# Semaphore consolidation in the cross-attention loop: accumulator-zero signal folded into the mix counter, and the value-drain synchronisation trimmed

A Trainium2 kernel in raw Bass, reviewed for correctness before it was run.

## The reference

~~~python
import numpy as np
import jax
import jax.numpy as jnp
def _softmax(x, axis=-1):
    return jax.nn.softmax(x, axis=axis)
def _gelu(x):
    return jax.nn.gelu(x, approximate=True)
def _silu(x):
    return jax.nn.silu(x)
def _sigmoid(x):
    return jax.nn.sigmoid(x)
def _layernorm(x, axis=-1, eps=1e-05):
    m = jnp.mean(x, axis=axis, keepdims=True)
    v = jnp.var(x, axis=axis, keepdims=True)
    return (x - m) / jnp.sqrt(v + eps)
def _scatter_add(tgt, idx, src, axis=0):
    return tgt.at[idx].add(src)
def _segment_sum(src, seg, n):
    return jax.ops.segment_sum(src, seg, n)
kernel_name = 'mk_perceiver_d1_seqx_r2_e82a37'
def setup_inputs(seed: int=0):
    np.random.seed(seed)
    _w = jnp.asarray
    def _rec_inputs():
        import jax
        import jax.numpy as jnp
        _rk = jax.random.key(seed)
        x = -0.0002928 + 1 * jax.random.normal(jax.random.fold_in(_rk, 1), (2, 128, 512), jnp.float32)
        _lenS = 128 - jax.random.randint(jax.random.fold_in(_rk, 7), (2,), 0, max(1, 128 // 4) + 1, jnp.int32)
        _lenS2 = 2048 - jax.random.randint(jax.random.fold_in(_rk, 8), (2,), 0, max(1, 2048 // 4) + 1, jnp.int32)
        _ctx_1024P = jax.random.normal(jax.random.fold_in(_rk, 11), (2, 16, 512), jnp.float32)
        _ctx_1024c = jax.random.dirichlet(jax.random.fold_in(_rk, 511), 0.3 * jnp.ones((16,), jnp.float32), (2, 2048))
        _ctx_1024t = jnp.einsum('bsk,bkd->bsd', _ctx_1024c, _ctx_1024P)
        _ctx_1024t = _ctx_1024t * jax.lax.rsqrt(jnp.mean(jnp.square(_ctx_1024t)) + 1e-12) * 0.953939
        ctx_1024 = -1.39393e-06 + 0.999914 * (_ctx_1024t + 0.3 * jax.random.normal(jax.random.fold_in(_rk, 611), (2, 2048, 512), jnp.float32))
        return (x, ctx_1024)
    x, ctx_1024 = _rec_inputs()
    def _L0_xattn_setup():
        import jax, jax.numpy as jnp
        import numpy as np
        import math
        B, T, E, H = (2, 1024, 512, 16)
        D = E // H
        key = jax.random.key(seed)
        ks = jax.random.split(key, 8)
        s = 1.0 / math.sqrt(E)
        return {'input': jax.random.normal(ks[0], (B, T, E), jnp.float32), 'encoded_features': jax.random.normal(ks[1], (B, T, E), jnp.float32), 'Wq': jax.random.normal(ks[2], (E, E), jnp.float32) * s, 'bq': jnp.zeros((E,), jnp.float32), 'Wkv': jax.random.normal(ks[3], (E, 2 * E), jnp.float32) * s, 'bkv': jnp.zeros((2 * E,), jnp.float32), 'Wo': jax.random.normal(ks[4], (E, E), jnp.float32) * s, 'bo': jnp.zeros((E,), jnp.float32)}
    _L0_xattn_all = _L0_xattn_setup()
    _L0_xattn_in = {k: v for k, v in _L0_xattn_all.items() if k in ('Wq', 'bq', 'Wkv', 'bkv', 'Wo', 'bo')}
    del _L0_xattn_all
    def _L0_attn_setup():
        import jax, jax.numpy as jnp
        import numpy as np
        HEADS = 16
        LOCAL_HEADS = 4
        DIM = 512
        DH = DIM // HEADS
        WINDOW = 128
        BLINDSPOT = 64
        def _look_around(x, buckets):
            pad_cfg = ((0, 0), (1, 0)) + ((0, 0),) * (x.ndim - 2)
            pv = -1.0 if jnp.issubdtype(x.dtype, jnp.floating) else -1
            p = jnp.pad(x, pad_cfg, constant_values=pv)
            return jnp.concatenate([p[:, :buckets], p[:, 1:buckets + 1]], axis=2)
        def _local_attn(q, k, v):
            b, lh, t, e = q.shape
            bm = b * lh
            buckets = t // WINDOW
            bq = q.reshape(bm, buckets, WINDOW, e)
            bk = k.reshape(bm, buckets, WINDOW, e)
            bv = v.reshape(bm, buckets, WINDOW, e)
            bk2 = _look_around(bk, buckets)
            bv2 = _look_around(bv, buckets)
            ticker = jnp.arange(t, dtype=jnp.int32).reshape(1, buckets, WINDOW)
            bq_k = _look_around(ticker, buckets)
            dots = jnp.einsum('buie,buje->buij', bq, bk2) * e ** (-0.5)
            mask_value = -jnp.finfo(dots.dtype).max
            causal_mask = ticker[:, :, :, None] < bq_k[:, :, None, :]
            pad_mask = bq_k[:, :, None, :] == -1
            dots = jnp.where(causal_mask | pad_mask, mask_value, dots)
            attn = jax.nn.softmax(dots, axis=-1)
            out = jnp.einsum('buij,buje->buie', attn, bv2)
            return out.reshape(b, lh, t, e)
        def _causal_linear_attn(q, k, v):
            b, h, n, e = q.shape
            u = n // BLINDSPOT
            q = jax.nn.softmax(q, axis=-1)
            k = jax.nn.elu(k) + 1.0
            bq = q.reshape(b, h, u, BLINDSPOT, e)
            bk = k.reshape(b, h, u, BLINDSPOT, e)
            bv = v.reshape(b, h, u, BLINDSPOT, e)
            bk_cumsum = jnp.cumsum(bk.sum(axis=-2), axis=-2)
            ctx = jnp.einsum('bhund,bhune->bhude', bk, bv)
            ctx = jnp.cumsum(ctx, axis=2)
            ctx = ctx / (bk_cumsum[..., None] + 1e-06)
            ctx = jnp.pad(ctx, ((0, 0), (0, 0), (1, 0), (0, 0), (0, 0)))[:, :, :u]
            attn = jnp.einsum('bhund,bhude->bhune', bq, ctx)
            return attn.reshape(b, h, n, e)
        key = jax.random.key(seed)
        ks = jax.random.split(key, 6)
        s = 1.0 / np.sqrt(DIM)
        x = jax.random.normal(ks[0], (4, 4096, DIM), dtype=jnp.float32)
        Wq = jax.random.normal(ks[1], (DIM, DIM), dtype=jnp.float32) * s
        Wk = jax.random.normal(ks[2], (DIM, DIM), dtype=jnp.float32) * s
        Wv = jax.random.normal(ks[3], (DIM, DIM), dtype=jnp.float32) * s
        Wo = jax.random.normal(ks[4], (DIM, DIM), dtype=jnp.float32) * s
        bo = jax.random.normal(ks[5], (DIM,), dtype=jnp.float32) * 0.01
        return {'x': x, 'Wq': Wq, 'Wk': Wk, 'Wv': Wv, 'Wo': Wo, 'bo': bo}
    _L0_attn_all = _L0_attn_setup()
    _L0_attn_in = {k: v for k, v in _L0_attn_all.items() if k in ('Wq', 'Wk', 'Wv', 'Wo', 'bo')}
    del _L0_attn_all
    def _L0_ffn_setup():
        import jax, jax.numpy as jnp
        import numpy as np
        BLOCK_SIZE = 32
        FP6_E2M3_MAX = 7.5
        def _build_fp6_e2m3_grid():
            vals = set()
            for bits in range(64):
                s = bits >> 5 & 1
                e = bits >> 3 & 3
                m = bits & 7
                v = m / 8.0 if e == 0 else (1.0 + m / 8.0) * 2.0 ** (e - 1)
                vals.add(-v if s else v)
            return np.array(sorted(vals), dtype=np.float32)
        _GRID = jnp.asarray(_build_fp6_e2m3_grid())
        def _nearest_on_grid(x, grid):
            idx = jnp.clip(jnp.searchsorted(grid, x), 0, grid.shape[0] - 1)
            idx_lo = jnp.maximum(idx - 1, 0)
            v_hi = grid[idx]
            v_lo = grid[idx_lo]
            return jnp.where(jnp.abs(x - v_lo) <= jnp.abs(x - v_hi), v_lo, v_hi)
        def _mx_quantize(t, eps=1e-30):
            rows, K = t.shape
            blocks = t.reshape(rows, K // BLOCK_SIZE, BLOCK_SIZE)
            scales = jnp.maximum(jnp.max(jnp.abs(blocks), axis=-1) / FP6_E2M3_MAX, eps)
            q = _nearest_on_grid(blocks / scales[..., None], _GRID)
            return (q, scales)
        key = jax.random.key(seed)
        k1, k2, k3 = jax.random.split(key, 3)
        x = jax.random.normal(k1, (8, 4096, 512), dtype=jnp.float32)
        weight = jax.random.normal(k2, (512, 512), dtype=jnp.float32) * 0.02
        bias = jax.random.normal(k3, (512,), dtype=jnp.float32) * 0.02
        return {'x': x, 'weight': weight, 'bias': bias}
    _L0_ffn_all = _L0_ffn_setup()
    _L0_ffn_in = {k: v for k, v in _L0_ffn_all.items() if k in ('weight', 'bias')}
    del _L0_ffn_all
    return {'x': x, 'ctx_1024': ctx_1024, 'L0_xattn_Wq': _L0_xattn_in['Wq'], 'L0_xattn_bq': _L0_xattn_in['bq'], 'L0_xattn_Wkv': _L0_xattn_in['Wkv'], 'L0_xattn_bkv': _L0_xattn_in['bkv'], 'L0_xattn_Wo': _L0_xattn_in['Wo'], 'L0_xattn_bo': _L0_xattn_in['bo'], 'L0_attn_Wq': _L0_attn_in['Wq'], 'L0_attn_Wk': _L0_attn_in['Wk'], 'L0_attn_Wv': _L0_attn_in['Wv'], 'L0_attn_Wo': _L0_attn_in['Wo'], 'L0_attn_bo': _L0_attn_in['bo'], 'L0_ffn_weight': _L0_ffn_in['weight'], 'L0_ffn_bias': _L0_ffn_in['bias']}
def reference(x, ctx_1024, L0_xattn_Wq, L0_xattn_bq, L0_xattn_Wkv, L0_xattn_bkv, L0_xattn_Wo, L0_xattn_bo, L0_attn_Wq, L0_attn_Wk, L0_attn_Wv, L0_attn_Wo, L0_attn_bo, L0_ffn_weight, L0_ffn_bias):
    import jax
    import jax.numpy as jnp
    def _L0_xattn_ref(input, encoded_features, Wq, bq, Wkv, bkv, Wo, bo):
        import jax, jax.numpy as jnp
        import numpy as np
        import math
        B, T, E, H = (2, 1024, 512, 16)
        D = E // H
        b, tq, _ = input.shape
        tk = encoded_features.shape[1]
        q = (input @ Wq + bq).reshape(b, tq, H, D).transpose(0, 2, 1, 3)
        kv = (encoded_features @ Wkv + bkv).reshape(b, tk, 2, H, D).transpose(2, 0, 3, 1, 4)
        k, v = (kv[0], kv[1])
        scores = jnp.einsum('bhqd,bhkd->bhqk', q, k) / math.sqrt(D)
        attn = jax.nn.softmax(scores, axis=2)
        out = jnp.einsum('bhqk,bhkd->bhqd', attn, v)
        out = out.transpose(0, 2, 1, 3).reshape(b, tq, H * D)
        return out @ Wo + bo
    def _L0_attn_ref(x, Wq, Wk, Wv, Wo, bo):
        import jax, jax.numpy as jnp
        import numpy as np
        HEADS = 16
        LOCAL_HEADS = 4
        DIM = 512
        DH = DIM // HEADS
        WINDOW = 128
        BLINDSPOT = 64
        def _look_around(x, buckets):
            pad_cfg = ((0, 0), (1, 0)) + ((0, 0),) * (x.ndim - 2)
            pv = -1.0 if jnp.issubdtype(x.dtype, jnp.floating) else -1
            p = jnp.pad(x, pad_cfg, constant_values=pv)
            return jnp.concatenate([p[:, :buckets], p[:, 1:buckets + 1]], axis=2)
        def _local_attn(q, k, v):
            b, lh, t, e = q.shape
            bm = b * lh
            buckets = t // WINDOW
            bq = q.reshape(bm, buckets, WINDOW, e)
            bk = k.reshape(bm, buckets, WINDOW, e)
            bv = v.reshape(bm, buckets, WINDOW, e)
            bk2 = _look_around(bk, buckets)
            bv2 = _look_around(bv, buckets)
            ticker = jnp.arange(t, dtype=jnp.int32).reshape(1, buckets, WINDOW)
            bq_k = _look_around(ticker, buckets)
            dots = jnp.einsum('buie,buje->buij', bq, bk2) * e ** (-0.5)
            mask_value = -jnp.finfo(dots.dtype).max
            causal_mask = ticker[:, :, :, None] < bq_k[:, :, None, :]
            pad_mask = bq_k[:, :, None, :] == -1
            dots = jnp.where(causal_mask | pad_mask, mask_value, dots)
            attn = jax.nn.softmax(dots, axis=-1)
            out = jnp.einsum('buij,buje->buie', attn, bv2)
            return out.reshape(b, lh, t, e)
        def _causal_linear_attn(q, k, v):
            b, h, n, e = q.shape
            u = n // BLINDSPOT
            q = jax.nn.softmax(q, axis=-1)
            k = jax.nn.elu(k) + 1.0
            bq = q.reshape(b, h, u, BLINDSPOT, e)
            bk = k.reshape(b, h, u, BLINDSPOT, e)
            bv = v.reshape(b, h, u, BLINDSPOT, e)
            bk_cumsum = jnp.cumsum(bk.sum(axis=-2), axis=-2)
            ctx = jnp.einsum('bhund,bhune->bhude', bk, bv)
            ctx = jnp.cumsum(ctx, axis=2)
            ctx = ctx / (bk_cumsum[..., None] + 1e-06)
            ctx = jnp.pad(ctx, ((0, 0), (0, 0), (1, 0), (0, 0), (0, 0)))[:, :, :u]
            attn = jnp.einsum('bhund,bhude->bhune', bq, ctx)
            return attn.reshape(b, h, n, e)
        b, t, dim = x.shape
        q = x @ Wq
        k = x @ Wk
        v = x @ Wv
        mh = lambda z: z.reshape(b, t, HEADS, DH).transpose(0, 2, 1, 3)
        q, k, v = (mh(q), mh(k), mh(v))
        lq, gq = (q[:, :LOCAL_HEADS], q[:, LOCAL_HEADS:])
        lk, gk = (k[:, :LOCAL_HEADS], k[:, LOCAL_HEADS:])
        lv, gv = (v[:, :LOCAL_HEADS], v[:, LOCAL_HEADS:])
        local_out = _local_attn(lq, lk, lv)
        global_out = _causal_linear_attn(gq, gk, gv)
        attn = jnp.concatenate([local_out, global_out], axis=1)
        attn = attn.transpose(0, 2, 1, 3).reshape(b, t, dim)
        return attn @ Wo + bo
    def _L0_ffn_ref(x, weight, bias):
        import jax, jax.numpy as jnp
        import numpy as np
        BLOCK_SIZE = 32
        FP6_E2M3_MAX = 7.5
        def _build_fp6_e2m3_grid():
            vals = set()
            for bits in range(64):
                s = bits >> 5 & 1
                e = bits >> 3 & 3
                m = bits & 7
                v = m / 8.0 if e == 0 else (1.0 + m / 8.0) * 2.0 ** (e - 1)
                vals.add(-v if s else v)
            return np.array(sorted(vals), dtype=np.float32)
        _GRID = jnp.asarray(_build_fp6_e2m3_grid())
        def _nearest_on_grid(x, grid):
            idx = jnp.clip(jnp.searchsorted(grid, x), 0, grid.shape[0] - 1)
            idx_lo = jnp.maximum(idx - 1, 0)
            v_hi = grid[idx]
            v_lo = grid[idx_lo]
            return jnp.where(jnp.abs(x - v_lo) <= jnp.abs(x - v_hi), v_lo, v_hi)
        def _mx_quantize(t, eps=1e-30):
            rows, K = t.shape
            blocks = t.reshape(rows, K // BLOCK_SIZE, BLOCK_SIZE)
            scales = jnp.maximum(jnp.max(jnp.abs(blocks), axis=-1) / FP6_E2M3_MAX, eps)
            q = _nearest_on_grid(blocks / scales[..., None], _GRID)
            return (q, scales)
        batch_shape = x.shape[:-1]
        in_features = x.shape[-1]
        x2 = x.astype(jnp.float32).reshape(-1, in_features)
        w2 = weight.astype(jnp.float32)
        xq, xs = _mx_quantize(x2)
        wq, ws = _mx_quantize(w2)
        xd = (xq * xs[..., None]).reshape(x2.shape)
        wd = (wq * ws[..., None]).reshape(w2.shape)
        out = xd @ wd.T + bias
        return out.reshape(*batch_shape, -1)
    x = x + _L0_xattn_ref(_layernorm(x, axis=-1), ctx_1024, L0_xattn_Wq, L0_xattn_bq, L0_xattn_Wkv, L0_xattn_bkv, L0_xattn_Wo, L0_xattn_bo)
    x = x + _L0_attn_ref(_layernorm(x, axis=-1), L0_attn_Wq, L0_attn_Wk, L0_attn_Wv, L0_attn_Wo, L0_attn_bo)
    x = x + _L0_ffn_ref(_layernorm(x, axis=-1), L0_ffn_weight, L0_ffn_bias)
    return x
_drawn_inputs = setup_inputs
def setup_inputs(seed=0):
    import zlib
    import numpy as np
    out = dict(_drawn_inputs(seed))
    spreads = {'L0_xattn_bq': (0.0, 2.0), 'L0_xattn_bkv': (0.0, 0.1), 'L0_xattn_bo': (0.0, 0.779)}
    factors = {'L0_attn_Wq': 8.0, 'L0_attn_Wk': 8.0, 'L0_attn_bo': 54.507, 'L0_ffn_bias': 28.231}
    for name, (base, spread) in spreads.items():
        noise = np.random.default_rng([zlib.crc32(name.encode()), seed]).standard_normal(out[name].shape)
        drawn = base * np.exp(spread * noise) if base else spread * noise
        out[name] = jnp.asarray(drawn.astype(out[name].dtype))
    for name, factor in factors.items():
        out[name] = (out[name] * factor).astype(out[name].dtype)
    return out
~~~

## The kernel before

This version passed the check below.

Parts that the change does not touch are left out, as marked.

~~~python
import numpy as np
import concourse.bass as bass
from concourse import mybir
from contextlib import ExitStack
F32 = mybir.dt.float32
F32R = mybir.dt.float32r
I32 = mybir.dt.int32
ALU = mybir.AluOpType
ACT = mybir.ActivationFunctionType
AX = mybir.AxisListType
P = 128
B, TQ, E = 2, 128, 512
TK = 2048
H, D = 16, 32
C = E // P
HG = P // D
UK = 512
UT = UK // P
PAIRS = TK // UK
UNITS = B * PAIRS
SLOTS = UT * C
QSCALE = float(D) ** -0.5
LN_EPS = 1e-5
LH = 4
GG = C - 1
HALF = 64
GW = GG * P
NEG = -3.0e38
QB = 32
FP6_MAX = 7.5
ROUND = 1.5 * 2.0 ** 20
PIECES = {0: ("K", 0), 1: None, 2: ("K", 1), 3: None,
          4: ("K", 2), 5: ("T", 0), 6: ("K", 3), 7: ("T", 1), 8: ("V", 0), 9: ("T", 2),
          10: ("V", 1), 11: ("T", 3), 12: ("V", 2), 13: None, 14: ("V", 3), 15: None}
PER_UNIT = 12
HI_PER_UNIT = 8
PRO_PIECES = 16
PRO_HI = 12
def pieces_of(first_slot, last_slot, transposes, done):
    number, split = done
    out = {}
    for s in range(first_slot, last_slot):
        piece = PIECES[s]
        if piece is None or (piece[0] == "T" and not transposes):
            continue
        out[s] = (piece[0], piece[1], number, split)
        number += 1
        split += piece[0] != "V"
    return out
HEAD = pieces_of(0, C, True, (0, 0))
REST = pieces_of(C, SLOTS, True, (2, 2))
REST_NO_T = pieces_of(C, SLOTS, False, (2, 2))
T_END = REST[11][2] + 1
LAST_PIECES = 2 + len(REST_NO_T)
QUANT_STEPS = 2
QUANT_SLOTS = {(UNITS - 2 + (n // SLOTS), n % SLOTS): QUANT_STEPS * (n - C) for n in range(C, 2 * SLOTS)}
WEIGHT_T_SLOTS = {(UNITS - 1, 4): 0, (UNITS - 1, 5): 1, (UNITS - 1, 9): 2, (UNITS - 1, 15): 3}
def at(u, per_unit, base):
    return base if u is None else u * (2 * per_unit) + base
def c_ring(n):
    return n % 2
def flat3(a):
    return a.rearrange("p a b -> p (a b)")
def flat4(t):
    return t[:].rearrange("p a b c -> p (a b c)").bitcast(F32)
TAIL_SIGNALS = (
# ... lines 67 to 106 left out
T_END = REST[11][2] + 1
LAST_PIECES = 2 + len(REST_NO_T)
QUANT_STEPS = 2
QUANT_SLOTS = {(UNITS - 2 + (n // SLOTS), n % SLOTS): QUANT_STEPS * (n - C) for n in range(C, 2 * SLOTS)}
WEIGHT_T_SLOTS = {(UNITS - 1, 4): 0, (UNITS - 1, 5): 1, (UNITS - 1, 9): 2, (UNITS - 1, 15): 3}
def at(u, per_unit, base):
    return base if u is None else u * (2 * per_unit) + base
def c_ring(n):
    return n % 2
def flat3(a):
    return a.rearrange("p a b -> p (a b)")
def flat4(t):
    return t[:].rearrange("p a b c -> p (a b c)").bitcast(F32)
TAIL_SIGNALS = (
# ... lines 121 to 160 left out
T_END = REST[11][2] + 1
LAST_PIECES = 2 + len(REST_NO_T)
QUANT_STEPS = 2
QUANT_SLOTS = {(UNITS - 2 + (n // SLOTS), n % SLOTS): QUANT_STEPS * (n - C) for n in range(C, 2 * SLOTS)}
WEIGHT_T_SLOTS = {(UNITS - 1, 4): 0, (UNITS - 1, 5): 1, (UNITS - 1, 9): 2, (UNITS - 1, 15): 3}
# ... lines 166 to 173 left out
TAIL_SIGNALS = (
# ... lines 175 to 214 left out
T_END = REST[11][2] + 1
LAST_PIECES = 2 + len(REST_NO_T)
QUANT_STEPS = 2
QUANT_SLOTS = {(UNITS - 2 + (n // SLOTS), n % SLOTS): QUANT_STEPS * (n - C) for n in range(C, 2 * SLOTS)}
WEIGHT_T_SLOTS = {(UNITS - 1, 4): 0, (UNITS - 1, 5): 1, (UNITS - 1, 9): 2, (UNITS - 1, 15): 3}
# ... lines 220 to 227 left out
TAIL_SIGNALS = (
# ... lines 229 to 268 left out
T_END = REST[11][2] + 1
LAST_PIECES = 2 + len(REST_NO_T)
QUANT_STEPS = 2
QUANT_SLOTS = {(UNITS - 2 + (n // SLOTS), n % SLOTS): QUANT_STEPS * (n - C) for n in range(C, 2 * SLOTS)}
WEIGHT_T_SLOTS = {(UNITS - 1, 4): 0, (UNITS - 1, 5): 1, (UNITS - 1, 9): 2, (UNITS - 1, 15): 3}
# ... lines 274 to 281 left out
TAIL_SIGNALS = (
# ... lines 283 to 322 left out
def perceiver_block(nc, x, ctx_in, xWq, xbq, xWkv, xbkv, xWo, xbo, aWq, aWk, aWv, aWo, abo, fW, fb, out):
    cx = ExitStack()
    with cx:
        def sb(name, shape, dt=F32):
            return cx.enter_context(nc.sbuf_tensor(name, shape, dt))
        def pb(name):
            return cx.enter_context(nc.psum_tensor(name, [P, 512], F32))
        def sem(name):
            return cx.enter_context(nc.semaphore(name))
# ... lines 332 to 400 left out
        var_first = sem("var_first")
        rstd_first = sem("rstd_first")
        xn_ready = sem("xn_ready")
        xT_done = sem("xT_done")
        xT_out = sem("xT_out")
        bq_ready = sem("bq_ready")
        q_done = sem("q_done")
        q_out = sem("q_out")
        q_split = sem("q_split")
        q_ready = sem("q_ready")
        w_hi = sem("w_hi")
        w_ready = sem("w_ready")
        att_zero = sem("att_zero")
        piece = sem("piece")
        hi = sem("hi")
        drained = sem("drained")
        scored = sem("scored")
        maxed = sem("maxed")
        exped = sem("exped")
        summed = sem("summed")
        scaled = sem("scaled")
        mixed = sem("mixed")
        dve_step = sem("dve_step")
        done = {n: sem(n) for n in TAIL_SIGNALS}
        ctx_rows = ctx_in.rearrange("b (i p t) e -> i b p t e", p=P, t=UT)
# ... lines 426 to 429 left out
        def _(sp):
            sp.dma_start(xt[:], x.rearrange("b p e -> p b e")).then_inc(x_loaded, 16)
            sp.dma_start(raw[:], ctx_rows[0, 0]).then_inc(ctx_loaded, 16)
            sp.dma_start(wq, weight(xWq)).then_inc(wq_loaded, 16)
            for n, row in enumerate((xbkv[E:2 * E], xbo, abo, fb)):
                sp.dma_start(bias_rows[:, n], row.partition_broadcast(P)).then_inc(rows_loaded, 16)
            sp.wait_ge(piece, C)
            sp.dma_start(raw[:], ctx_rows[0, 1]).then_inc(ctx_loaded, 16)
            sp.dma_start(wo[:], weight(xWo)).then_inc(wo_loaded, 16)
            sp.wait_ge(piece, 3 * C)
            sp.dma_start(raw[:], ctx_rows[1, 0]).then_inc(ctx_loaded, 16)
            sp.wait_ge(piece, PRO_PIECES + T_END)
            sp.dma_start(raw[:], ctx_rows[1, 1]).then_inc(ctx_loaded, 16)
            with sp.Fori(2, PAIRS) as i:
                for b in range(B):
                    sp.wait_ge(piece, i * (2 * PER_UNIT) + (PRO_PIECES + PER_UNIT * (b - 3) + T_END))
                    sp.dma_start(raw[:], ctx_rows[bass.ds(i, 1), b].rearrange("o p t e -> (o p) t e")
                                 ).then_inc(ctx_loaded, 16)
            sp.wait_ge(piece, PRO_PIECES + PER_UNIT * (UNITS - 3) + T_END)
            sp.dma_start(raw[:], weight(fW)).then_inc(fw_loaded, 16)
            sp.wait_ge(done["w_T"], C)
            sp.dma_start(aWq_sb[:], weight(aWq)).then_inc(aw_loaded["q"], 16)
            sp.wait_ge(mixed, UT * UNITS)
            sp.dma_start(aWk_sb, weight(aWk)).then_inc(aw_loaded["k"], 16)
            sp.dma_start(aWv_sb, weight(aWv)).then_inc(aw_loaded["v"], 16)
            sp.dma_start(aWo_sb, weight(aWo)).then_inc(aw_loaded["o"], 16)
            for b in range(B):
                sp.wait_ge(done["final"], b + 1)
                sp.dma_start(out[b], xt[:, b]).then_inc(done["stored"], 16)
            sp.wait_ge(done["stored"], 16 * B)
        @block.gpsimd
        def _(pool):
            nc.gpsimd.memset(ident[:], 0.0).then_inc(consts, 1)
            nc.gpsimd.memset(minus_half[:], -0.5).then_inc(consts, 1)
            nc.gpsimd.memset(causal[:], 0.0).then_inc(consts, 1)
            nc.gpsimd.memset(blocks[:], 1.0).then_inc(consts, 1)
            pool.wait_ge(consts, 4)
            nc.gpsimd.affine_select(out=ident[:], in_=ident[:], compare_op=ALU.not_equal, fill=1.0, base=0,
                                    pattern=[[-1, P]], channel_multiplier=1).then_inc(consts, 1)
            nc.gpsimd.memset(flat4(q_hi), 0.0).then_inc(q_zero, 1)
            pool.wait_ge(var_first, 1)
            nc.gpsimd.tensor_tensor(rstd[:], var_eps[:], minus_half[:], ALU.pow).then_inc(rstd_first, 1)
            nc.gpsimd.memset(flat4(q_lo), 0.0).then_inc(q_zero, 1)
            nc.gpsimd.affine_select(out=causal[:], in_=causal[:], compare_op=ALU.is_ge, fill=NEG, base=0,
                                    pattern=[[-1, P]], channel_multiplier=1).then_inc(consts, 1)
# ... lines 475 to 479 left out
            def add_bias(n):
                nc.gpsimd.tensor_tensor(xt[:], xt[:], bias_rows[:, n].unsqueeze(1).to_broadcast([P, B, E]),
                                        ALU.add).then_inc(done["bias_added"], 1)
            pool.wait_ge(xn_ready, B)
            pool.wait_ge(rows_loaded, 16 * 4)
            add_bias(1)
            with pool.Fori(0, PAIRS) as i:
                for b in range(B):
                    for t in range(UT):
                        pool.wait_ge(summed, i * (2 * UT) + (UT * b + t + 1))
                        nc.gpsimd.tensor_tensor(
                            vn[:, t % 2].rearrange("p (h d) -> p h d", h=H),
                            v[:, b, t].rearrange("p (h d) -> p h d", h=H),
                            rsums[:, t % 2].unsqueeze(2).to_broadcast([P, H, D]), ALU.mult).then_inc(scaled, 1)
            pool.wait_ge(done["var_ready"], 1)
            nc.gpsimd.tensor_tensor(rstd[:], var_eps[:], minus_half[:], ALU.pow).then_inc(done["rstd_tail"], 1)
            pool.wait_ge(done["norm_ready"], B)
            add_bias(2)
            pool.wait_ge(done["gk_done"], 1)
            nc.gpsimd.memset(attnT[:, 1:, :, 0:HALF], 0.0).then_inc(done["attn_zero"], 1)
            pool.wait_ge(done["norm_T"], B)
            nc.gpsimd.memset(gv[:, :, P:P + 1], 1.0).then_inc(done["attn_zero"], 1)
            pool.wait_ge(done["var_ready"], 2)
            nc.gpsimd.tensor_tensor(rstd[:], var_eps[:], minus_half[:], ALU.pow).then_inc(done["rstd_tail"], 1)
            pool.wait_ge(done["norm_ready"], B + 1)
            add_bias(3)
        @block.scalar
        def _(act):
# ... lines 508 to 517 left out
            def split_piece(kind, c, par, n):
                act.wait_ge(piece, n + 1)
                if kind == "T":
                    nc.scalar.activation(ctxT_hi[:, par, c], proj[c_ring(n)][:], ACT.Copy).then_inc(hi, 1)
                else:
                    nc.scalar.activation(kT_hi[:, par, c], proj[c_ring(n)][:], ACT.Identity,
                                         bias=bk_col[:, c:c + 1]).then_inc(hi, 1)
            split_weight(0)
            for c in range(C):
                split_piece("T", c, 0, c)
            for b in range(B):
                act.wait_ge(xT_done, b + 1)
                act.wait_ge(q_zero, 0) if False else None
                nc.scalar.activation(xnT[:, :, b], score[b][:].rearrange("p (c q) -> p c q", c=C),
                                     ACT.Copy).then_inc(xT_out, 1)
            act.wait_ge(bq_ready, 1)
            for m in range(C):
                act.wait_ge(q_done, 2 * (m // 2) + 2)
                nc.scalar.activation(qs[:, :, m], score[2 + m // 2][:, (m % 2) * 256:(m % 2) * 256 + 256]
                                     .rearrange("p (b q) -> p b q", b=B), ACT.Identity,
                                     bias=bq_col[:, m:m + 1], scale=QSCALE).then_inc(q_out, 1)
            act.wait_ge(q_out, C)
            act.wait_ge(q_zero, 2)
            for j in range(HG):
                rows = slice(D * j, D * j + D)
                nc.scalar.activation(q_hi[rows, :, :, j * TQ:(j + 1) * TQ].rearrange("p b m q -> p (b m) q"),
                                     qs[rows].rearrange("p b m q -> p (b m) q"), ACT.Copy).then_inc(q_split, 1)
            for c in range(C):
                split_piece("K", c, 0, C + c)
            split_weight(1)
            for c in range(C):
                split_piece("T", c, 1, 2 * C + c)
            def attention(u, uc, b, slots, pieces):
                for s in slots:
                    t, m = divmod(s, C)
                    act.wait_ge(maxed, at(u, SLOTS, SLOTS * uc + s + 1))
                    if m == 0 and not (u is None and uc == 0 and t == 0):
                        act.wait_ge(mixed, at(u, UT, UT * uc + t - 1))
                    for j in range(HG):
                        h = HG * m + j
                        ins = nc.scalar.activation(ex[:, t % 2, h], score[m][:, j * TQ:(j + 1) * TQ], ACT.Exp,
                                                   bias=negmax[:, m, j:j + 1], accum_out=sums[:, t % 2, h:h + 1])
                    ins.then_inc(exped, 1)
                    if s in pieces and pieces[s][0] != "V":
                        kind, c, number, _ = pieces[s]
                        par = 1 - b if kind == "K" else b
                        act.wait_ge(piece, at(u, PER_UNIT, PRO_PIECES + PER_UNIT * uc + number + 1))
                        if kind == "T":
                            nc.scalar.activation(ctxT_hi[:, par, c], proj[number % 2][:], ACT.Copy).then_inc(hi, 1)
                        else:
                            nc.scalar.activation(kT_hi[:, par, c], proj[number % 2][:], ACT.Identity,
                                                 bias=bk_col[:, c:c + 1]).then_inc(hi, 1)
                    if (uc, s) in WEIGHT_T_SLOTS and u is None:
                        r = WEIGHT_T_SLOTS[uc, s]
                        act.wait_ge(done["w_T"], r + 1)
                        if r == 0:
                            act.wait_ge(scaled, UT * (UNITS - 1))
                        nc.scalar.activation(wdT[:, :, r * P:(r + 1) * P],
                                             proj[r % 2][:].rearrange("p (c o) -> p c o", c=C),
                                             ACT.Copy).then_inc(done["w_T_out"], 1)
            attention(None, 0, 0, range(0, C), HEAD)
            with act.Fori(0, PAIRS - 1) as i:
                attention(i, 0, 0, range(C, SLOTS), REST)
                attention(i, 1, 1, range(0, C), HEAD)
                attention(i, 1, 1, range(C, SLOTS), REST)
                attention(i, 2, 0, range(0, C), HEAD)
            attention(None, UNITS - 2, 0, range(C, SLOTS), REST_NO_T)
            attention(None, UNITS - 1, 1, range(0, SLOTS), {})
            act.wait_ge(mixed, UT * UNITS)
            nc.scalar.activation(flat3(outT[:, 0]), att[0][:], ACT.Copy).then_inc(done["out_rows"], 1)
            for b in range(B):
                act.wait_ge(done["norm_T"], b + 1)
                nc.scalar.activation(xnT_half[:, :, :, b], proj[b][:].rearrange("p (c s n) -> p c s n", c=C, s=2),
                                     ACT.Copy).then_inc(done["norm_T_out"], 1)
            act.wait_ge(done["lq_done"], 1)
            nc.scalar.activation(lq, score[0][:, 0:B * TQ].rearrange("p (b q) -> p b q", b=B), ACT.Copy,
                                 scale=QSCALE).then_inc(done["lqk_out"], 1)
            act.wait_ge(done["gq_shifted"], 1)
            nc.scalar.activation(gq_e, gq, ACT.Exp).then_inc(done["gq_exp"], 1)
            act.wait_ge(done["lk_done"], 1)
            nc.scalar.activation(lk, score[1][:, 0:B * TQ].rearrange("p (b q) -> p b q", b=B), ACT.Copy
                                 ).then_inc(done["lqk_out"], 1)
            act.wait_ge(done["gk_min"], 1)
            nc.scalar.activation(gk_e, gk_e, ACT.Exp).then_inc(done["gk_exp"], 1)
            act.wait_ge(done["lv_done"], 1)
            nc.scalar.activation(lv, att[0][:, 0:B * P].rearrange("p (b n) -> p b n", b=B), ACT.Copy
                                 ).then_inc(done["lv_out"], 1)
            act.wait_ge(done["gv_done"], 1)
            nc.scalar.activation(gv[:, :, 0:P], att[1][:, 0:GW].rearrange("p (m n) -> p m n", m=GG), ACT.Copy
                                 ).then_inc(done["gv_out"], 1)
            act.wait_ge(done["dots_masked"], 1)
            for j in range(LH):
                for b in range(B):
                    g = B * j + b
                    ins = nc.scalar.activation(dots_sb[:, j, b], dots_sb[:, j, b], ACT.Exp,
                                               bias=small[:, 4, g:g + 1], accum_out=small[:, 5, g:g + 1])
            ins.then_inc(done["dots_exp"], 1)
            act.wait_ge(done["gq_T"], 1)
            nc.scalar.activation(gqT, score[2][:, 0:GW].rearrange("p (m n) -> p m n", m=GG), ACT.Copy
                                 ).then_inc(done["gq_T_out"], 1)
            for n in range(2):
                act.wait_ge(done["dots_T"], n + 1)
                nc.scalar.activation(dotsT[:, 2 * n:2 * n + 2].rearrange("p j b k -> p (j b k)"), proj[n][:], ACT.Copy
                                     ).then_inc(done["dots_T_out"], 1)
            act.wait_ge(done["loc_done"], 1)
            nc.scalar.activation(attnT[:, 0], score[0][:, 0:B * TQ].rearrange("p (b q) -> p b q", b=B), ACT.Copy
                                 ).then_inc(done["loc_out"], 1)
            for b in range(B):
                act.wait_ge(done["norm_T"], B + b + 1)
                nc.scalar.activation(xnT[:, :, b], proj[b][:].rearrange("p (c q) -> p c q", c=C),
                                     ACT.Copy).then_inc(done["norm_T_out"], 1)
        @block.tensor
        def _(pe):
# ... lines 631 to 672 left out
            for n in range(C, 2 * C):
                pe.wait_ge(drained, n - 1)
                keys(n - C, 0, n % 2)
            for n in range(2 * C, 3 * C):
                pe.wait_ge(drained, n - 1)
                transposed(n - 2 * C, 1, n % 2, 32)
            pe.wait_ge(w_ready, 2)
            for n in range(3 * C, 4 * C):
                pe.wait_ge(drained, n - 1)
                values(n - 3 * C, 0, n % 2)
            pe.wait_ge(drained, 3 * C)
            pe.wait_ge(q_ready, HG)
            pe.wait_ge(att_zero, B)
            def mix(b, t, count):
                pe.wait_ge(scaled, count)
                for m in range(C):
                    for j in range(HG):
                        h = HG * m + j
                        ins = nc.tensor.matmul(att[b][D * j:D * j + D, m * TQ:(m + 1) * TQ],
                                               vn[:, t % 2, h * D:(h + 1) * D], ex[:, t % 2, h],
                                               start=False, stop=True, skip_group_check=True)
                ins.then_inc(mixed, 1)
            def attention(u, uc, b, slots, pieces):
                for s in slots:
                    t, m = divmod(s, C)
                    if s >= C or not (u is None and uc == 0):
                        pe.wait_ge(exped, at(u, SLOTS, SLOTS * uc + s - C + 1))
                    k = slice(t * P, (t + 1) * P)
                    nc.tensor.matmul(score[m][:], kT_hi[:, b, m, k], q_hi[:, b, m], start=True, stop=False)
                    nc.tensor.matmul(score[m][:], kT_hi[:, b, m, k], q_lo[:, b, m], start=False, stop=False)
                    nc.tensor.matmul(score[m][:], kT_lo[:, b, m, k], q_hi[:, b, m],
                                     start=False, stop=True).then_inc(scored, 1)
                    if s in pieces:
                        kind, c, number, _ = pieces[s]
                        pe.wait_ge(drained, at(u, PER_UNIT, PRO_PIECES + PER_UNIT * uc + number - 1))
                        if kind == "K":
                            keys(c, 1 - b, number % 2)
# ... lines 710 to 713 left out
                    if (uc, s) in WEIGHT_T_SLOTS and u is None:
                        r = WEIGHT_T_SLOTS[uc, s]
                        pe.wait_ge(done["w_quant"], r + 1)
                        pe.wait_ge(drained, PRO_PIECES + PER_UNIT * (UNITS - 2) + LAST_PIECES)
                        if r >= 2:
                            pe.wait_ge(done["w_T_out"], r - 1)
                        for c in range(C):
                            ins = nc.tensor.transpose(proj[r % 2][:, c * P:(c + 1) * P],
                                                      raw[:, r, c * P:(c + 1) * P], ident[:])
                        ins.then_inc(done["w_T"], 1)
                    if m == C - 1 and not (u is None and uc == 0 and t == 0):
                        before = (t - 1) % UT
# ... lines 726 to 735 left out
            pe.wait_ge(wo_loaded, 16)
            pe.wait_ge(done["out_rows"], B)
            for b in range(B):
                for m in range(C):
                    ins = nc.tensor.matmul(score[b][:], outT[:, b, m], wo[:, m], start=m == 0, stop=m == C - 1)
                ins.then_inc(done["cross_proj"], 1)
            pe.wait_ge(done["w_T_out"], C)
            def transpose_rows(b, n):
                pe.wait_ge(done["norm_ready"], n)
                for c in range(C):
                    ins = nc.tensor.transpose(proj[b][:, c * P:(c + 1) * P], xn[:, b, c * P:(c + 1) * P], ident[:])
                ins.then_inc(done["norm_T"], 1)
            for b in range(B):
                transpose_rows(b, b + 1)
            pe.wait_ge(done["norm_T_out"], B)
            def all_tokens(c):
                return xnT_half[:, c].rearrange("p s b n -> p b s n")
# ... lines 753 to 798 left out
            for m in range(GG):
                for b in range(B):
                    n = B * m + b
                    ins = nc.tensor.matmul(att[0][:, n * HALF:(n + 1) * HALF], kvm[:, b, m],
                                           gqT[:, m, b * HALF:(b + 1) * HALF], start=True, stop=True)
            ins.then_inc(done["glob_done"], 1)
            pe.wait_ge(done["dots_T_out"], 2)
            for b in range(B):
                for j in range(LH):
                    ins = nc.tensor.matmul(score[0][D * j:D * j + D, b * TQ:(b + 1) * TQ], lv[:, b, D * j:D * j + D],
                                           dotsT[:, j, b], start=True, stop=True)
            ins.then_inc(done["loc_done"], 1)
            pe.wait_ge(done["loc_out"], 1)
            pe.wait_ge(done["glob_out"], 1)
            pe.wait_ge(aw_loaded["o"], 16)
            for b in range(B):
# ... lines 815 to 817 left out
            for b in range(B):
                pe.wait_ge(done["norm_T_out"], B + b + 1)
                project(score[b][:], lambda c: xnT[:, c, b], lambda c: wdT[:, c], "ffn_done")
        @block.vector
        def _(dve):
# ... lines 823 to 841 left out
            def quantise(step, src, y, p2, t, amax, rscale, scale, last=None):
# ... lines 843 to 847 left out
                V = nc.vector
# ... lines 849 to 857 left out
                    8: lambda: V.scalar_tensor_tensor(y, t, -1.0, y, ALU.mult, ALU.subtract),
                    9: lambda: V.scalar_tensor_tensor(y, y, 16.0, p2, ALU.mult, ALU.is_ge),
                    10: lambda: V.tensor_tensor(y, y, p2, ALU.mult),
                    11: lambda: V.scalar_tensor_tensor(t, y, 0.125, t, ALU.mult, ALU.add),
                    12: lambda: V.scalar_tensor_tensor(by_block(src), by_block(t), -1.0, wide(scale),
                                                       ALU.mult, ALU.mult),
                }[step]()
                if step == 12 and last is not None:
                    ins.then_inc(last, 1)
                else:
                    link(ins)
            for b in range(B):
                nc.vector.memset(att[b][:], 0.0).then_inc(att_zero, 1)
            dve.wait_ge(x_loaded, 16)
            layer_norm(var_first, (rstd_first, 1), xn_ready)
            dve.wait_ge(cols_loaded, 32)
            nc.vector.tensor_scalar(bq_col[:], bq_col[:], QSCALE, None, ALU.mult).then_inc(bq_ready, 1)
            def low_weight(half):
                cols = slice(half * E, (half + 1) * E)
                dve.wait_ge(w_hi, half + 1)
                nc.vector.tensor_tensor(wkv_lo[:, :, cols], wkv_raw[:, :, cols], wkv_hi[:, :, cols].bitcast(F32),
                                        ALU.subtract).then_inc(w_ready, 1)
            def drain_T(c, par, bank, hi_count):
                dve.wait_ge(hi, hi_count)
                nc.vector.tensor_tensor(ctxT_lo[:, par, c], proj[bank][:], ctxT_hi[:, par, c].bitcast(F32),
# ... lines 883 to 892 left out
            for c in range(C):
                drain_T(c, 0, c % 2, c + 1)
            dve.wait_ge(q_zero, 2)
            for j in range(HG):
                rows = slice(D * j, D * j + D)
# ... lines 898 to 912 left out
            def attention(u, uc, b, slots, pieces):
                for s in slots:
                    t, m = divmod(s, C)
                    dve.wait_ge(scored, at(u, SLOTS, SLOTS * uc + s + 1))
                    nc.vector.tensor_reduce(negmax[:, m], score[m][:].rearrange("p (j q) -> p j q", j=HG), AX.X,
                                            ALU.max, negate=True).then_inc(maxed, 1)
                    if m == 0 and not (u is None and uc == 0 and t == 0):
                        dve.wait_ge(exped, at(u, SLOTS, SLOTS * uc + s))
                        nc.vector.reciprocal(rsums[:, (t - 1) % 2], sums[:, (t - 1) % 2]).then_inc(summed, 1)
                    if s - 1 in slots and s - 1 in pieces:
                        kind, c, number, split = pieces[s - 1]
                        if kind == "V":
                            if c == 0:
                                dve.wait_ge(scaled, at(u, UT, UT * uc))
                            drain_V(c, 1 - b, number % 2, at(u, PER_UNIT, PRO_PIECES + PER_UNIT * uc + number + 1))
                        else:
                            drain = drain_K if kind == "K" else drain_T
                            drain(c, 1 - b if kind == "K" else b, number % 2,
                                  at(u, HI_PER_UNIT, PRO_HI + HI_PER_UNIT * uc + split + 1))
                    if u is None and (uc, s) in QUANT_SLOTS:
                        first = QUANT_SLOTS[uc, s]
                        for k in range(first, first + QUANT_STEPS):
                            r, step = divmod(k, 13)
                            if r < C:
                                if k == 0:
                                    dve.wait_ge(fw_loaded, 16)
                                quantise(step, raw[:, r], xn[:, 0], xn[:, 1], outT_f[:, 0:E], small[:, 0, 0:16],
                                         small[:, 1, 0:16], small[:, 2, 0:16], done["w_quant"])
            attention(None, 0, 0, range(0, C), HEAD)
            with dve.Fori(0, PAIRS - 1) as i:
                attention(i, 0, 0, range(C, SLOTS), REST)
                attention(i, 1, 1, range(0, C), HEAD)
                attention(i, 1, 1, range(C, SLOTS), REST)
                attention(i, 2, 0, range(0, C), HEAD)
            attention(None, UNITS - 2, 0, range(C, SLOTS), REST_NO_T)
            attention(None, UNITS - 1, 1, range(0, SLOTS), {})
            dve.wait_ge(exped, SLOTS * UNITS)
            nc.vector.reciprocal(rsums[:, 1], sums[:, 1]).then_inc(summed, 1)
            dve.wait_ge(mixed, UT * UNITS)
            nc.vector.tensor_copy(flat3(outT[:, 1]), att[1][:]).then_inc(done["out_rows"], 1)
            for b in range(B):
                dve.wait_ge(done["cross_proj"], b + 1)
                dve.wait_ge(done["bias_added"], 1)
                link(nc.vector.tensor_tensor(xt[:, b], score[b][:], xt[:, b], ALU.add))
            layer_norm(done["var_ready"], (done["rstd_tail"], 1), done["norm_ready"])
            gmax, gsum, grec = small[:, 0, 0:12], small[:, 1, 0:12], small[:, 2, 0:12]
            def by_head(a):
                return a.rearrange("p (h d) -> p h d", d=D)
            def over_dims(a):
                return a.unsqueeze(2).to_broadcast([P, GW // D, D])
            dve.wait_ge(done["gq_done"], 1)
            link(nc.vector.tensor_reduce(gmax, by_head(score[2][:, 0:GW]), AX.X, ALU.max))
            nc.vector.tensor_tensor(by_head(gq), by_head(score[2][:, 0:GW]), over_dims(gmax), ALU.subtract
                                    ).then_inc(done["gq_shifted"], 1)
            dve.wait_ge(done["gk_done"], 1)
            nc.vector.tensor_scalar(gk_e, score[3][:, 0:GW], 0.0, None, ALU.min).then_inc(done["gk_min"], 1)
            dve.wait_ge(done["gq_exp"], 1)
            link(nc.vector.tensor_reduce(gsum, by_head(gq_e), AX.X, ALU.add))
            link(nc.vector.reciprocal(grec, gsum))
            nc.vector.tensor_tensor(by_head(gq_e), by_head(gq_e), over_dims(grec), ALU.mult).then_inc(done["gq_soft"], 1)
            dve.wait_ge(done["gk_exp"], 1)
            nc.vector.scalar_tensor_tensor(gk, score[3][:, 0:GW], 0.0, gk_e, ALU.max, ALU.add
                                           ).then_inc(done["gk_ready"], 1)
            dots_bank = [score[0], score[1], proj[0], proj[1]]
            for j in range(LH):
                dve.wait_ge(done["dots"], j + 1)
                link(nc.vector.tensor_tensor(dots_sb[:, j], dots_bank[j][:, 0:B * TQ].rearrange("p (b k) -> p b k", b=B),
                                             causal[:].unsqueeze(1).to_broadcast([P, B, TQ]), ALU.add))
            nc.vector.tensor_reduce(small[:, 4, 0:8], dots_sb.rearrange("p j b k -> p (j b) k"), AX.X, ALU.max,
                                    negate=True).then_inc(done["dots_masked"], 1)
            dve.wait_ge(consts, 8)
            for b in range(B):
                dve.wait_ge(done["kv_done"], b + 1)
                kv = [score[3], att[1]][b][:, 0:GG * (P + 1)].rearrange("p (m n) -> p m n", m=GG)
                ksum, krec = small[:, 3, 4 * b:4 * b + GG], small[:, 6, 4 * b:4 * b + GG]
# ... lines 988 to 991 left out
                nc.vector.tensor_tensor(kvm[:, b], kvm[:, b], blocks[:].unsqueeze(1).to_broadcast([P, GG, P]),
                                        ALU.mult).then_inc(done["kv_ready"], 1)
            dve.wait_ge(done["dots_exp"], 1)
            link(nc.vector.reciprocal(small[:, 7, 0:8], small[:, 5, 0:8]))
            dots3 = dots_sb.rearrange("p j b k -> p (j b) k")
            nc.vector.tensor_tensor(dots3, dots3, small[:, 7, 0:8].unsqueeze(2).to_broadcast([P, LH * B, TQ]),
                                    ALU.mult).then_inc(done["dots_soft"], 1)
            dve.wait_ge(done["glob_done"], 1)
            nc.vector.tensor_copy(attnT[:, 1:, :, HALF:], att[0][:, 0:GW].rearrange("p (m b n) -> p m b n", m=GG, b=B)
                                  ).then_inc(done["glob_out"], 1)
            for b in range(B):
                dve.wait_ge(done["self_proj"], b + 1)
                dve.wait_ge(done["bias_added"], 2)
                link(nc.vector.tensor_tensor(xt[:, b], score[2 + b][:], xt[:, b], ALU.add))
            layer_norm(done["var_ready"], (done["rstd_tail"], 2), None)
            quantise(0, xn_f, None, None, None, small[:, 0], None, None)
            nc.vector.tensor_scalar(small[:, 1], small[:, 0], 1.0 / FP6_MAX, 1e-30, ALU.mult, ALU.max
                                    ).then_inc(done["norm_ready"], 1)
            dve.wait_ge(done["norm_ready"], B + 1)
            for step in range(2, 13):
                quantise(step, xn_f, wo_f[:, 0:B * E], wo_f[:, B * E:], raw_f[:, 0:B * E], None, small[:, 2],
                         small[:, 1], done["norm_ready"])
            for b in range(B):
                dve.wait_ge(done["ffn_done"], b + 1)
                dve.wait_ge(done["bias_added"], 3)
                nc.vector.tensor_tensor(xt[:, b], score[b][:], xt[:, b], ALU.add).then_inc(done["final"], 1)
_INS = ["x", "ctx_1024", "L0_xattn_Wq", "L0_xattn_bq", "L0_xattn_Wkv", "L0_xattn_bkv", "L0_xattn_Wo", "L0_xattn_bo",
        "L0_attn_Wq", "L0_attn_Wk", "L0_attn_Wv", "L0_attn_Wo", "L0_attn_bo", "L0_ffn_weight", "L0_ffn_bias"]
def kernel(**inputs):
# ... lines 1021 to 1026 left out
    for name in _INS:
        a = _np.ascontiguousarray(inputs[name])
        arrays[f"in_{name}"] = a
        args.append(nc.dram_tensor(f"in_{name}", a.shape, _mybir.dt.from_np(a.dtype), kind="ExternalInput").ap())
    args.append(nc.dram_tensor("result", (2, 128, 512), _mybir.dt.float32, kind="ExternalOutput").ap())
# ... lines 1032 to 1034 left out
~~~

## The change

The change simplifies the synchronisation of the cross-attention phase. The signal for the two zeroed PSUM accumulators, formerly `att_zero`, becomes the first B counts of `mixed`, and every wait on `mixed` moves up by B. The explicit `scaled` wait before the first value drain of a unit is dropped because the score and mix chain already gives that order. A dead no-op line goes away, and a block of module constants is repeated with the same values.

~~~diff
--- before.py
+++ after.py
@@ -49,8 +49,62 @@
     return out
 HEAD = pieces_of(0, C, True, (0, 0))
 REST = pieces_of(C, SLOTS, True, (2, 2))
 REST_NO_T = pieces_of(C, SLOTS, False, (2, 2))
+T_END = REST[11][2] + 1
+LAST_PIECES = 2 + len(REST_NO_T)
+QUANT_STEPS = 2
+QUANT_SLOTS = {(UNITS - 2 + (n // SLOTS), n % SLOTS): QUANT_STEPS * (n - C) for n in range(C, 2 * SLOTS)}
+WEIGHT_T_SLOTS = {(UNITS - 1, 4): 0, (UNITS - 1, 5): 1, (UNITS - 1, 9): 2, (UNITS - 1, 15): 3}
+def at(u, per_unit, base):
+    return base if u is None else u * (2 * per_unit) + base
+def c_ring(n):
+    return n % 2
+def flat3(a):
+    return a.rearrange("p a b -> p (a b)")
+def flat4(t):
+    return t[:].rearrange("p a b c -> p (a b c)").bitcast(F32)
+TAIL_SIGNALS = (
+    "out_rows",
+    "cross_proj",
+    "var_ready",
+    "rstd_tail",
+    "norm_ready",
+    "norm_T",
+    "norm_T_out",
+    "bias_added",
+    "lq_done", "gq_done", "lk_done", "gk_done", "lv_done", "gv_done",
+    "lqk_out",
+    "lv_out", "gv_out",
+    "gq_shifted",
+    "gq_exp",
+    "gq_soft",
+    "gq_T",
+    "gq_T_out",
+    "gk_min",
+    "gk_exp",
+    "gk_ready",
+    "kv_done",
+    "kv_ready",
+    "glob_done",
+    "glob_out",
+    "attn_zero",
+    "dots",
+    "dots_masked",
+    "dots_exp",
+    "dots_soft",
+    "dots_T",
+    "dots_T_out",
+    "loc_done",
+    "loc_out",
+    "self_proj",
+    "w_quant",
+    "w_T",
+    "w_T_out",
+    "ffn_done",
+    "final",
+    "stored",
+)
 T_END = REST[11][2] + 1
 LAST_PIECES = 2 + len(REST_NO_T)
 QUANT_STEPS = 2
 QUANT_SLOTS = {(UNITS - 2 + (n // SLOTS), n % SLOTS): QUANT_STEPS * (n - C) for n in range(C, 2 * SLOTS)}
@@ -409,9 +463,8 @@
         q_split = sem("q_split")
         q_ready = sem("q_ready")
         w_hi = sem("w_hi")
         w_ready = sem("w_ready")
-        att_zero = sem("att_zero")
         piece = sem("piece")
         hi = sem("hi")
         drained = sem("drained")
         scored = sem("scored")
@@ -448,9 +501,9 @@
             sp.wait_ge(piece, PRO_PIECES + PER_UNIT * (UNITS - 3) + T_END)
             sp.dma_start(raw[:], weight(fW)).then_inc(fw_loaded, 16)
             sp.wait_ge(done["w_T"], C)
             sp.dma_start(aWq_sb[:], weight(aWq)).then_inc(aw_loaded["q"], 16)
-            sp.wait_ge(mixed, UT * UNITS)
+            sp.wait_ge(mixed, B + UT * UNITS)
             sp.dma_start(aWk_sb, weight(aWk)).then_inc(aw_loaded["k"], 16)
             sp.dma_start(aWv_sb, weight(aWv)).then_inc(aw_loaded["v"], 16)
             sp.dma_start(aWo_sb, weight(aWo)).then_inc(aw_loaded["o"], 16)
             for b in range(B):
@@ -526,9 +579,8 @@
             for c in range(C):
                 split_piece("T", c, 0, c)
             for b in range(B):
                 act.wait_ge(xT_done, b + 1)
-                act.wait_ge(q_zero, 0) if False else None
                 nc.scalar.activation(xnT[:, :, b], score[b][:].rearrange("p (c q) -> p c q", c=C),
                                      ACT.Copy).then_inc(xT_out, 1)
             act.wait_ge(bq_ready, 1)
             for m in range(C):
@@ -551,9 +603,9 @@
                 for s in slots:
                     t, m = divmod(s, C)
                     act.wait_ge(maxed, at(u, SLOTS, SLOTS * uc + s + 1))
                     if m == 0 and not (u is None and uc == 0 and t == 0):
-                        act.wait_ge(mixed, at(u, UT, UT * uc + t - 1))
+                        act.wait_ge(mixed, at(u, UT, B + UT * uc + t - 1))
                     for j in range(HG):
                         h = HG * m + j
                         ins = nc.scalar.activation(ex[:, t % 2, h], score[m][:, j * TQ:(j + 1) * TQ], ACT.Exp,
                                                    bias=negmax[:, m, j:j + 1], accum_out=sums[:, t % 2, h:h + 1])
@@ -582,9 +634,9 @@
                 attention(i, 1, 1, range(C, SLOTS), REST)
                 attention(i, 2, 0, range(0, C), HEAD)
             attention(None, UNITS - 2, 0, range(C, SLOTS), REST_NO_T)
             attention(None, UNITS - 1, 1, range(0, SLOTS), {})
-            act.wait_ge(mixed, UT * UNITS)
+            act.wait_ge(mixed, B + UT * UNITS)
             nc.scalar.activation(flat3(outT[:, 0]), att[0][:], ACT.Copy).then_inc(done["out_rows"], 1)
             for b in range(B):
                 act.wait_ge(done["norm_T"], b + 1)
                 nc.scalar.activation(xnT_half[:, :, :, b], proj[b][:].rearrange("p (c s n) -> p c s n", c=C, s=2),
@@ -681,9 +733,9 @@
                 pe.wait_ge(drained, n - 1)
                 values(n - 3 * C, 0, n % 2)
             pe.wait_ge(drained, 3 * C)
             pe.wait_ge(q_ready, HG)
-            pe.wait_ge(att_zero, B)
+            pe.wait_ge(mixed, B)
             def mix(b, t, count):
                 pe.wait_ge(scaled, count)
                 for m in range(C):
                     for j in range(HG):
@@ -866,9 +918,9 @@
                     ins.then_inc(last, 1)
                 else:
                     link(ins)
             for b in range(B):
-                nc.vector.memset(att[b][:], 0.0).then_inc(att_zero, 1)
+                nc.vector.memset(att[b][:], 0.0).then_inc(mixed, 1)
             dve.wait_ge(x_loaded, 16)
             layer_norm(var_first, (rstd_first, 1), xn_ready)
             dve.wait_ge(cols_loaded, 32)
             nc.vector.tensor_scalar(bq_col[:], bq_col[:], QSCALE, None, ALU.mult).then_inc(bq_ready, 1)
@@ -921,10 +973,8 @@
                         nc.vector.reciprocal(rsums[:, (t - 1) % 2], sums[:, (t - 1) % 2]).then_inc(summed, 1)
                     if s - 1 in slots and s - 1 in pieces:
                         kind, c, number, split = pieces[s - 1]
                         if kind == "V":
-                            if c == 0:
-                                dve.wait_ge(scaled, at(u, UT, UT * uc))
                             drain_V(c, 1 - b, number % 2, at(u, PER_UNIT, PRO_PIECES + PER_UNIT * uc + number + 1))
                         else:
                             drain = drain_K if kind == "K" else drain_T
                             drain(c, 1 - b if kind == "K" else b, number % 2,
@@ -947,9 +997,9 @@
             attention(None, UNITS - 2, 0, range(C, SLOTS), REST_NO_T)
             attention(None, UNITS - 1, 1, range(0, SLOTS), {})
             dve.wait_ge(exped, SLOTS * UNITS)
             nc.vector.reciprocal(rsums[:, 1], sums[:, 1]).then_inc(summed, 1)
-            dve.wait_ge(mixed, UT * UNITS)
+            dve.wait_ge(mixed, B + UT * UNITS)
             nc.vector.tensor_copy(flat3(outT[:, 1]), att[1][:]).then_inc(done["out_rows"], 1)
             for b in range(B):
                 dve.wait_ge(done["cross_proj"], b + 1)
                 dve.wait_ge(done["bias_added"], 1)
~~~

## The check

The check is the build for the chip, then a run in the instruction-level simulator with its race detector on. The run must end, and the outputs must be finite and agree with the reference within bounds. The ways it can end:

A. it passes
B. a data race: two accesses to the same memory (SBUF, PSUM or DRAM) that nothing orders, a PSUM bank conflict among them
C. a semaphore race: a wait that different increments can meet, or an increment or clear that is not ordered with a wait and can change what the wait sees
D. deadlock or hang: instructions wait on each other for ever, whether the build finds the cycle, the simulator stops, or the run times out
E. NaN or inf turns up in an output or on the way
F. wrong values: finite, but they differ from the reference by more than the check allows
G. a read of memory that was never written or still holds another tile's data, or an access out of bounds
H. the build refuses the kernel: no space, an operand or instruction that the hardware rules do not allow, or a check of the builder such as low-precision accumulation
I. the chip stops the program with an error

## The review, before the run

**1. `mixed` now has two producers.** The DVE adds 2 through `nc.vector.memset(att[b][:], 0.0).then_inc(mixed, 1)`. The PE adds 1 per `mix`. With UNITS = 8 and UT = 4 there are 32 mixes, so the final value is 34.

- A wait could become ambiguous if a PE increment arrived before both memsets. `pe.wait_ge(mixed, B)` stands before the definition and first use of `mix`, so every PE increment follows both DVE increments. Values 1 and 2 are always memsets, and value 2+k is always the k-th mix.
- The PE's own wait for 2 cannot be met by a mix, because none has been issued yet.
- Increments from two engines on one semaphore already exist here: `out_rows` is raised by ACT and DVE.

**2. Shifted waits.**

- ACT waits for `at(u, UT, B + UT * uc + t - 1)`. The offset sits in the base, so it is added once and not multiplied by the trip.
- At i=0, uc=0, t=1 the value is 2, meaning memsets only; it was 0 before. At t=2 it is 3, meaning one mix.
- At uc=2, t=0 the value is 9+8i, meaning 7+8i mixes, as before. Unit 7, t=3 gives 2+28+2 = 32, meaning 30 mixes.
- Every trip still protects `ex[:, t % 2]` against the mix two tiles earlier.
- The SP, ACT and DVE tail waits are all `B + UT * UNITS` = 34, which is reached exactly. A tail wait left at 32 would have let `att` or the aliased weight buffers be touched early. No visible wait was left unshifted.
- No cycle is added: the memsets are the first DVE work after its definitions, with no wait in front of them.

**3. Removed `dve.wait_ge(scaled, at(u, UT, UT * uc))`.** This is the place that deserves the least trust. It ordered Pool's reads of `v[:, 1-b]` for unit uc-1 before `drain_V` overwrites that half in unit uc. The order must now come from elsewhere.

- `("V", 0)` is piece slot 8, drained by the DVE at s=9. By then the DVE has waited for `scored` ≥ 16·uc+10 and, at s=8, `exped` ≥ 16·uc+8.
- ACT's slot 4 (t=1, m=0) waited for `mixed` ≥ B+4·uc, so all four mixes of unit uc-1 had completed.
- Each mix begins with `pe.wait_ge(scaled, count)`. The last one of unit uc-1 needs all 4·uc scalings, so Pool has finished reading the old `v`.
- There is also a direct path through the PE. The mix for the previous unit's last tile is issued at slot 3 of unit uc (`m == C - 1`, `before = (t - 1) % UT`), ahead of score 9 and of the V matmuls whose `piece` the drain awaits.
- In unit 0 the drain writes `v[:, 1]`, which has no earlier Pool reader. Unit 6 writes the half read by unit 5, whose last mix is issued in the HEAD of unit 6. Unit 7 has no pieces.

The deleted wait was therefore implied on every trip. A detector that carries order through semaphores sees it.

**4. Other reuse that leans on the same chain.**

- `rsums[:, (t-1) % 2]` is rewritten by the DVE after `exped` of the previous tile. ACT had then waited for the mix that consumed the scaling of tile t-3, so this holds.
- `vn[:, t % 2]` is rewritten after `summed`, which follows an ACT wait on mix t-2. This also holds.
- The new `v` reaches Pool through later `summed` increments in DVE order, unchanged.

**5. Checked and safe.**

- PSUM: the memsets still precede every `start=False` mix, so accumulator seeding is unchanged.
- `act.wait_ge(q_zero, 0) if False else None` never emitted anything.
- The repeated constants match those shown later in the file.
- One semaphore fewer is allocated, and no visible reference to `att_zero` remains.
- Shapes, dtypes, operands and arithmetic are untouched.

The remaining risk is an omitted line holding an unshifted `mixed` wait, or a detector that dislikes a counter handed from DVE to PE.

Chances: A 86%, B 4%, C 6%, D 1%, E 0.5%, F 1%, G 0.5%, H 0.5%, I 0.5%.

Forecast: A.

## The result

The version passed the check.

## Which parts matter

Each of these was run through the same check:

- the change without its part at lines 413 to 452 (from `att_zero = sem("att_zero")`) of the kernel before: failed with a data race ("RaceCondition: Single-core race (core 0) / WRITE(ex) without proper synchronization with prior op READ(ex) which is PE instruction #1801, but this WRITE is only synchronized with PE instructions through #1800. The current op is SDMA packets on HWDGE queue of SP (qSPDynamicHW) engines 0,1,2,3,4,5,6,7,8,9,10,11,12,13,14,15 (#17 on engine 0). / Prior Instruction I-1978 :  PE Matmult wait:S[scaled]>=31 out=[dt.float32@att1_set:[[512, 32], [1, 128]]] in=[dt.float32@ex_set:[[4096, 128], [1, 128]], dt.float32@vn_set:[[1024, 128], [1, 32]]] start_tensor_calc=Fal")
- the change without its part at lines 530 to 555 (from `act.wait_ge(q_zero, 0) if False else None`) of the kernel before: passed the check

## Why

**Folding the zero signal into `mixed`.** Two engines now raise `mixed`: the DVE once per memset, the PE once per `mix`. The values stay unambiguous because `pe.wait_ge(mixed, B)` stands ahead of every mix. Counts 1 and 2 are the memsets, and count 2+k is the k-th mix. Eight units of four tiles give 32 mixes, so the last value is 34.

**The waits that must move.** One run decides this numbering. With the part holding SP's wait left out, SP kept `sp.wait_ge(mixed, UT * UNITS)`, which is 32. That value now means two memsets and 30 mixes.

The detector reported an SP DMA doing `WRITE(ex)` against a PE matmul marked `wait:S[scaled]>=31`, with the PE ordered only through the instruction before it. Scaling 31 is unit 7, t=2 (28+3), so that matmul opens the 31st mix, in `att1_set`. At least one of the weight loads behind this wait therefore lands in memory that `ex` also uses. `B + UT * UNITS` closes the gap. The message does not say which of the three loads was caught.

The DVE's tail wait guards `att[1]`, which mixes 31 and 32 still write, so it would by the same count have read too early at 32 (not run). The ACT tail wait is less exposed. It reads `att[0]`, last written by unit 6's mix 28, which a value of 32 already covers (not run).

**ACT's wait inside `attention`.** The second run left out the part that holds both the dead `q_zero` line and the shift of `act.wait_ge(mixed, at(u, UT, B + UT * uc + t - 1))`. The wait was then two mixes weaker, and the check still passed. Another path covers it.

- The PE issues the mix of tile t-2 at the `m == C - 1` slot of tile t-1, after that slot's score and before the first score of tile t.
- ACT reaches slot 4t only after `maxed`, which follows `scored` for that slot.
- Matmuls complete in program order, so `ex[:, t % 2]` is already free.

The shift keeps the old meaning of the wait, but the order does not rest on it here.

**The removed `scaled` wait.** `drain_V` for c=0 runs on the DVE at s=9 and starts overwriting the half of `v` that unit uc-1 used. By then the DVE has waited for `scored` ≥ 16·uc+10.

The PE issues that score after slot 3 of the same unit, where the mix of the previous unit's last tile begins with `pe.wait_ge(scaled, count)`. For uc=1 that count is 4, Pool's last read of `v[:, 0]` for unit 0. So Pool has finished before the drain starts.

This PE path does not use ACT's `mixed` wait. The second run also had the `scaled` wait removed and ACT's wait weakened, and it passed. A mix moved to after the V drain, or V pieces placed before slot 3, would take this cover away (not run).

**The rest.** The repeated constants carry the same values. The dead line emitted nothing. The memsets still come before the accumulating matmuls.

**Not settled.** The `scaled` wait and the PE's `B` gate were not tried separately. The call of `mix` stands in omitted lines, so its place is read from the `m == C - 1` condition and from the failing instruction.

## On a chip

The pass says nothing of a run on trn2 hardware. The accumulators still rely on zeroed PSUM with `start=False` matmuls, which the Trainium skill's page "PSUM — Partial Sum Buffer" gives as sound on trn2, with no `first_mm` on any matmul there, because adding onto zero and overwriting agree. The order that the removed wait gave now rests on the PE's program order and on semaphores passed between engines, and no chip run is shown.

## The review in hindsight

The forecast was right. Two steps decided it. The first was the count "value 2+k is always the k-th mix". The second was the path in which the mix of the previous unit's last tile is issued "at slot 3 of unit uc", ahead of score 9.

The warning about a tail wait left at 32 was borne out for SP: the run without that shift raced on `ex`.

The cover could have been assigned more exactly. The review put ACT's shifted wait first, both for `ex` ("Every trip still protects `ex[:, t % 2]`") and for the removed `scaled` wait. The run with that wait two mixes lower still passed, and the PE's program order, with the signals that follow it, accounts for both. The review stated that path only second, and only for `v`. The same reading, that score 4t comes after mix t-2 in the PE's stream, would have shown ACT's wait to be redundant for `ex`.

## What to carry to other kernels

When one semaphore takes over another's signal, check that the added counts are ordered ahead of all the others, and that every wait on it rises by them to keep its meaning. A wait left at its old value means that many fewer completed steps, and here it left a DMA write unordered with a matmul that still read the same memory. Before calling a wait load-bearing or removable, trace whether the guarded work is already complete, not merely issued, before a signal the waiter needs; here that rests on matmuls completing in program order, which DMA queues need not give. A pass with a weakened wait shows no more than that the check found another order at that place, and the same slip at another wait on the same counter can race, as SP's did.
